# A change to a kernel

A Trainium2 kernel in raw Bass. Each change is traced through the code before it is run; then its result is given, and at the end why.

## The inputs

From the reference program:

~~~python
kernel_name = 'mk_xattn_ffn_d2_seqx_r8_b64c0d'
~~~

The reference program's inputs, by name, type and shape:

~~~text
x: float32 [16, 128, 256]
fside_S2_0: float32 [128]
ctx_2048: float32 [16, 128, 256]
L0_xattn_k: float32 [16, 256]
L0_ffn_W: float32 [256, 256]
L0_ffn_bias: float32 [256]
L0_ffn_rw1: float32 [64, 256]
L0_ffn_rb1: float32 [64]
L0_ffn_rw2: float32 [32, 64]
L0_ffn_rb2: float32 [32]
L0_ffn_A: float32 [16, 16, 256]
L0_ffn_B: float32 [16, 256, 16]
L0_ffn_gates: float32 [16]
L1_xattn_wq: float32 [256, 256]
L1_xattn_bq: float32 [256]
L1_xattn_wkv: float32 [512, 256]
L1_xattn_bkv: float32 [512]
L1_xattn_wp: float32 [256, 256]
L1_xattn_bp: float32 [256]
L1_ffn_router_w: float32 [32, 256]
L1_ffn_expert_bias: float32 [32]
L1_ffn_gate_w: float32 [32, 128, 256]
L1_ffn_up_w: float32 [32, 128, 256]
L1_ffn_down_w: float32 [32, 256, 128]
L1_ffn_shared_gate_w: float32 [128, 256]
L1_ffn_shared_up_w: float32 [128, 256]
L1_ffn_shared_down_w: float32 [256, 128]
~~~

## The kernel

This version passes the check below. Parts that the changes do not touch are left out, as marked.

~~~python
from contextlib import ExitStack
import numpy as np
import concourse.bass as bass
from concourse import mybir
F32 = mybir.dt.float32
BF16 = mybir.dt.bfloat16
U32 = mybir.dt.uint32
ALU = mybir.AluOpType
ACT = mybir.ActivationFunctionType
AX = mybir.AxisListType
NB = 16
NE = 32
GB = 4
MAGIC = 12582912.0
PACK = [("ident", 128), ("par", 2), ("cols", 4), ("rw1", 128), ("rw2", 16),
        ("W", 512), ("A", 512), ("B", 512), ("wk", 512), ("wv", 512), ("rw", 64)]
# ... lines 17 to 22 left out
ROWS = [("skip", 128), ("bias", 256), ("rb2", 16), ("gates", 16), ("bq", 256), ("bv", 256), ("bp", 256), ("eb", 32), ("iota", 32)]
# ... lines 24 to 29 left out
class Engine:
    def __init__(self, sem):
        self.sem, self.count, self.queue, self.seen = sem, 0, [], {}
    def _waits(self, waits):
        for w in waits:
            if w is None:
                continue
            if isinstance(w, list):
                self._waits(w)
                continue
            sem, val = w
            if self.seen.get(id(sem), 0) < val:
                self.seen[id(sem)] = val
                self.queue.append(lambda e, s=sem, v=val: e.wait_ge(s, v))
    def __call__(self, fn, *waits, inc=True):
        self._waits(waits)
        if not inc:
            self.queue.append(fn)
            return None
        self.count += 1
        self.queue.append(lambda e: fn(e).then_inc(self.sem, 1))
        return (self.sem, self.count)
    def dma(self, sem, out, in_, *waits):
        self._waits(waits)
        sem[1] += 16
        self.queue.append(lambda e: e.dma_start(out, in_).then_inc(sem[0], 16))
        return (sem[0], sem[1])
    def run(self, e):
# ... lines 58 to 73 stand in the diff
        def sb(name, shape, dt=F32):
            return ctx.enter_context(nc.sbuf_tensor(name, shape, dt))
        def sem(name):
            return ctx.enter_context(nc.semaphore(name))
        def dsem(name):
            return [sem(name), 0]
        def ring(name, shape, n, dt=F32):
            return Ring([sb(f"{name}{i}", shape, dt) for i in range(n)])
        PE, DVE, AC, PO, SP = (Engine(sem(n)) for n in ("s_pe", "s_dve", "s_act", "s_pool", "s_sp"))
        xs = sb("xs", [128, NB, 256])
        cT = sb("cT", [128, 2, NB, 128])
# ... lines 85 to 93 left out
        ident = P("ident")
        psum = Ring([ctx.enter_context(nc.psum_tensor(f"ps{i}", [128, 512], F32)) for i in range(6)])
        psO = Ring([ctx.enter_context(nc.psum_tensor(f"po{i}", [128, 512], F32)) for i in range(2)])
# ... lines 97 to 100 left out
        t_x, t_cT = [None] * 4, [None] * 4
        def load_group(g):
            s = slice(GB * g, GB * g + GB)
            t_x[g] = SP.dma(d_x[g], xs[:, s, :], xv[:, s, :])
# ... lines 105 to 114 left out
        half = sb("half", [128, NE])
# ... lines 116 to 122 left out
        c_eps = PO(lambda e: e.memset(epsc[:, :], 1e-5))
        c_ones = PO(lambda e: e.memset(ones[:, :], 1.0))
        c_idb = DVE(lambda e: e.tensor_copy(idb[:, :], ident), t_pk)
        cols = P("cols")
        c_nrb = DVE(lambda e: e.tensor_scalar(nrb1[:, :], cols[0:64, 1:2], -1.0, None, ALU.mult))
        c_bk = [DVE(lambda e, c=c: e.tensor_scalar(bkm[:, c, :], P("par"), cols[:, 2 + c:3 + c], None, ALU.mult))
                for c in range(2)]
# ... lines 130 to 149 stand in the diff
            return pi, p, t
        big = sb("big", [128, 2, 4096])
        wint = sb("wint", [128, 2, 2, 256], BF16)
        swb = sb("swb", [128, 2, 256])
        wtmp = big[:, 1, 1024:1536]
        wtb = big[:, 1, 1536:1792].bitcast(BF16)
        wsm = sb("wsm", [128, 8])
        wdg = big[:, 1, 1792:2048].rearrange("p (c n) -> p c n", c=2)
        t_wint = []
        t_qp = SP.dma(dsem("d_qp"), big[:, 1, 0:1024], a_qp)
        last = None
        for n in range(2):
            wv = big[:, 1, 512 * n:512 * n + 512].rearrange("p (c i) -> p c i", c=2)
            t = DVE(lambda e, wv=wv: e.tensor_reduce(wsm[:, 0:2], wv, AX.X, ALU.max, apply_absolute_value=True),
                    t_qp, last)
            t = DVE(lambda e: e.tensor_scalar(wsm[:, 2:4], wsm[:, 0:2], 1.0 / 127.0, 1e-8, ALU.mult, ALU.max), t)
            t = DVE(lambda e: e.reciprocal(wsm[:, 4:6], wsm[:, 2:4]), t)
            tt = []
            for c in range(2):
                s = slice(256 * c, 256 * c + 256)
                u = DVE(lambda e, wv=wv, c=c, s=s: e.tensor_scalar(wtmp[:, s], wv[:, c, :], wsm[:, 4 + c:5 + c], MAGIC,
                                                                ALU.mult, ALU.add), t)
                u = DVE(lambda e, s=s: e.tensor_scalar(wtb[:, s], wtmp[:, s], -MAGIC, None, ALU.add), u)
                u = DVE(lambda e, c=c: e.tensor_scalar(wdg[:, c, :], ident, wsm[:, 2 + c:3 + c], None, ALU.mult), t)
                tt.append(u)
            pi, p, w = psum.take()
            pb = p[:, :].bitcast(BF16)
            for c in range(2):
                for k in range(2):
                    o = 256 * k + 128 * c
                    u = PE(lambda e, o=o, c=c, k=k, pb=pb: e.transpose(pb[:, o:o + 128],
                           wtb[:, 256 * c + 128 * k:256 * c + 128 * k + 128], idb[:, :]), w, tt, c_idb)
            u2 = DVE(lambda e, n=n, pb=pb: e.tensor_copy(wint[:, n, :, :].rearrange("p a b -> p (a b)"), pb[:, 0:512]), u)
            psum.done(pi, u2)
            pi, p, w = psum.take()
            for c in range(2):
                u = PE(lambda e, c=c, p=p: e.matmul(p[:, 128 * c:128 * c + 128], ones[:, :], wdg[:, c, :],
                                               start=True, stop=True), w, tt, c_ones)
            u3 = DVE(lambda e, n=n, p=p: e.tensor_copy(swb[:, n, :], p[:, 0:256]), u)
            psum.done(pi, u3)
# ... lines 190 to 215 stand in the diff
                for c in range(2):
                    m = 128 * c + 64 * hh
                    i0 = vT[:, m:m + 64].rearrange("p (h i) -> p h i", h=8).unsqueeze(3).broadcast_to((128, 8, 8, 8))
                    i1 = cT[:, c, b, 64 * hh:64 * hh + 64].rearrange("p (h j) -> p h j", h=8).unsqueeze(2)\
                        .broadcast_to((128, 8, 8, 8))
                    o = kv[:, c, b % GB, :].rearrange("p (h i j) -> p h i j", h=8, i=8)
                    t = PO(lambda e, o=o, i0=i0, i1=i1: e.tensor_tensor(o, i0, i1, ALU.mult), te, wk, t_cT[g])
# ... lines 223 to 238 stand in the diff
                                                 s[:, c, :].unsqueeze(2).broadcast_to((128, 16, 8)), ALU.mult), t)
            s_r.done(si, t2)
            T["u", b] = (ui, u, t2)
# ... lines 242 to 250 stand in the diff
                po = p[:, :].rearrange("p (b h c) -> p b h c", b=GB, h=2)[:, :, h2, :]
                parts = [(0, 0)] if co == 0 else [(0, 1), (1, 0)]
                for n, (ci, d) in enumerate(parts):
                    last = h2 == 1 and n == len(parts) - 1
# ... lines 255 to 265 stand in the diff
            psum.done(pi, t)
            t = DVE(lambda e: e.tensor_reduce(AT[:, co, :, 16 * hp:16 * hp + 16].rearrange("p b (h j) -> p b h j", h=2),
                                              z[:, :].rearrange("p (b h i j) -> p b h j i", b=GB, h=2, i=8),
                                              AX.X, ALU.add), t, wa)
            z_r.done(zi, t)
            T["ATt", g] = t
        def A4(b):
            g = b // GB
            ai, AT, _ = T["AT", g]
            ui, u, tu = T["u", b]
# ... lines 276 to 283 stand in the diff
        xT_r = ring("xT", [128, 256], 4)
        hb_r = ring("hb", [64, 3, 128], 3)
        lg_r = ring("lg", [128, 80], 4)
        ix_r = ring("ix", [128, 8], 3, U32)
# ... lines 288 to 331 stand in the diff
            t = DVE(lambda e: e.tensor_scalar(c2, R("iota")[:, 0:16], ixf[:, 0:1], s[:, 0:1], ALU.is_equal, ALU.mult),
                    t, ti)
            t2 = DVE(lambda e: e.tensor_scalar(co, R("iota")[:, 0:16], ixf[:, 1:2], s[:, 1:2], ALU.is_equal, ALU.mult))
            t = DVE(lambda e: e.tensor_tensor(co, co, c2, ALU.add), t, t2)
            T["co", b] = (li, co, t)
# ... lines 337 to 363 stand in the diff
                   w, te, inc=False)
            for c in range(2):
                t = PE(lambda e, c=c: e.matmul(p[:, 0:256], wxT[:, 128 * c:128 * c + 128],
                                               P("B")[:, 256 * c:256 * c + 256], start=False, stop=(c == 1)),
# ... lines 368 to 373 stand in the diff
        xi_r = ring("xi", [128, 256], 2)
        xib_r = ring("xib", [128, 256], 2, BF16)
        xiT_r = ring("xiT", [128, 256], 2, BF16)
        q_r = ring("q", [128, 256], 2)
        qT_r = ring("qT", [128, 256], 3)
        kz_r = ring("kz", [128, 2, 2, 128], 3)
        v_r = ring("v", [128, 256], 3)
        sm_r = ring("sm", [128, 64], 4)
        P_r = ring("P", [128, 512], 3)
        PT_r = ring("PT", [128, 512], 3)
        o_r = ring("o", [128, 256], 2)
        def quantized(src, t, sc):
# ... lines 386 to 408 stand in the diff
            xiT_r.done(k, t)
# ... lines 410 to 422 stand in the diff
                                                            bias=bkm[:, o, m:m + 1], scale=P("par")[:, m:m + 1]),
# ... lines 424 to 453 stand in the diff
        def C2(b):
            ki, kz, tk_ = T["kz", b]
            vi, v, tv = T["v", b]
# ... lines 457 to 510 stand in the diff
                    t, tpv, w)
            psO.done(oi, t)
            T["o", b] = (i, o, t)
# ... lines 514 to 523 stand in the diff
            sm_r.done(si, t)
            t = DVE(lambda e: e.tensor_tensor(xs[:, b, :], xs[:, b, :], wt[:, :], ALU.add), t, T["xc", b])
            w_r.done(wi, t)
            T["xC", b] = t
        x4 = tk[:, :, :].rearrange("p h n -> p (h n)").rearrange("p (c b t) -> p c b t", c=2, b=NB)
# ... lines 529 to 544 stand in the diff
        sc, sb_, ra, rb, rc = (big[:, 0, 512 * i:512 * i + 512] for i in range(5))
        sc, sb_ = (v.rearrange("p (b e) -> p b e", e=NE) for v in (sc, sb_))
        m8 = sb("m8", [128, NB, 8])
        i8 = sb("i8", [128, NB, 8], U32)
        f8 = sb("f8", [128, NB, 8])
# ... lines 550 to 562 stand in the diff
            t = DVE(lambda e: e.reciprocal(B_, B_), t)
            t = DVE(lambda e: e.tensor_tensor(C_, C_, B_, ALU.mult), t, tl)
# ... lines 565 to 574 stand in the diff
                t1 = DVE(lambda e, b=b: e.max(m8[:, b, :], sb_[:, b, :]), t)
                t2 = DVE(lambda e, b=b: e.max_index(i8[:, b, :], m8[:, b, :], sb_[:, b, :]), t1)
            t = DVE(lambda e: e.tensor_copy(f8[:, :, :], i8[:, :, :]), t2)
            io = R("iota").unsqueeze(1).broadcast_to((128, NB, NE))
            A3_, B3_ = (v.rearrange("p (b e) -> p b e", e=NE) for v in (A_, B_))
            for k in range(4):
                o = A3_ if k == 0 else B3_
                t = DVE(lambda e, k=k, o=o: e.tensor_tensor(o, io, f8[:, :, k:k + 1].broadcast_to((128, NB, NE)),
                                                          ALU.is_equal), t)
                if k:
                    t = DVE(lambda e: e.tensor_tensor(A_, A_, B_, ALU.add), t)
            t = DVE(lambda e: e.tensor_tensor(A_, A_, S, ALU.mult), t)
            t = DVE(lambda e: e.tensor_reduce(den[:, 0, :], A3_, AX.X, ALU.add), t)
            t = DVE(lambda e: e.tensor_scalar(den[:, 0, :], den[:, 0, :], 1e-20, None, ALU.add), t)
            t = DVE(lambda e: e.reciprocal(den[:, 1, :], den[:, 0, :]), t)
            t = DVE(lambda e: e.tensor_tensor(pr[:, :, :], A3_, den[:, 1, :].unsqueeze(2).broadcast_to((128, NB, NE)),
                                              ALU.mult), t)
# ... lines 592 to 605 stand in the diff
                                                                 h[:, 128 * k:128 * k + 128], wd[:, :],
                                                                 start=True, stop=True), th, w, inc=(s == 1))
                    if q == 1:
                        hh_r.done(hi, t)
                    tl = []
# ... lines 611 to 685 stand in the diff
            o = cut[0]
            cut[0] += n
            return flat[:, 2560 + o:2560 + o + n]
# ... lines 689 to 702 stand in the diff
            to = SP.dma(d_out, ov[:, GB * g:GB * g + GB, :], xs[:, GB * g:GB * g + GB, :],
                        [T["acc", b] for b in range(GB * g, GB * g + GB)])
        SP._waits([to])
        block = ctx.enter_context(nc.Block())
        block.sync(SP.run)
        block.scalar(AC.run)
        block.gpsimd(PO.run)
        block.vector(DVE.run)
        block.tensor(PE.run)
def kernel(**inputs):
    import concourse.bacc as bacc
    from concourse.bass_utils import run_bass_kernel_spmd
    I = {k: np.asarray(v) for k, v in inputs.items()}
# ... lines 716 to 723 left out
    put("ident", np.eye(128, dtype=f))
# ... lines 725 to 734 left out
    put("wk", halves(I["L1_xattn_wkv"][:256].T))
    put("wv", halves(I["L1_xattn_wkv"][256:].T))
# ... lines 737 to 750 left out
    down = np.concatenate([I["L1_ffn_down_w"], I["L1_ffn_shared_down_w"][None]])
    gu = np.ascontiguousarray(np.concatenate([up(gate), up(upw)], 3))
    wd = np.ascontiguousarray(down.transpose(0, 2, 1))
    arrays = {"in_x": np.ascontiguousarray(I["x"]), "in_ctxT": ctxT, "in_tk": tk,
              "in_pack": pack, "in_qp": qp, "in_rows": rows, "in_gu": gu, "in_wd": wd}
    nc = bacc.Bacc("TRN2", target_bir_lowering=False, num_devices=1)
    args = [nc.dram_tensor(n, v.shape, mybir.dt.from_np(v.dtype), kind="ExternalInput").ap() for n, v in arrays.items()]
    args.append(nc.dram_tensor("out_0", (16, 128, 256), F32, kind="ExternalOutput").ap())
# ... lines 759 to 761 left out
~~~

## The check

Each version is built for the chip and then run in the instruction-level simulator with its race detector on. The run must end, and the outputs must be finite and agree with the reference within bounds. A version can fail by a data race, a semaphore race, a deadlock, NaN or inf, wrong values, a read of memory that it has not written, or a refusal by the build. The simulator fills memory that was never written with NaN and refuses most reads of bytes that still belong to an earlier tile.

## Change 1, to the kernel above

~~~diff
--- before.py
+++ after.py
@@ -58,16 +58,18 @@
         for fn in self.queue:
             fn(e)
 class Ring:
-    def __init__(self, slots):
-        self.slots, self.last, self.n = slots, [[] for _ in slots], 0
+    def __init__(self, slots, last=()):
+        self.slots = slots
+        self.free = [(i, list(last)) for i in range(len(slots))]
     def take(self):
-        i = self.n % len(self.slots)
-        self.n += 1
-        w, self.last[i] = self.last[i], None
-        assert w is not None
+        i, w = self.free.pop(0)
         return i, self.slots[i], w
+    def get(self):
+        while not self.free:
+            yield
+        return self.take()
     def done(self, i, *toks):
-        self.last[i] = list(toks)
+        self.free.append((i, list(toks)))
 def build(nc, a_x, a_ctxT, a_tk, a_pack, a_qp, a_rows, a_gu, a_wd, out):
     ctx = ExitStack()
     with ctx:
@@ -130,20 +132,22 @@
         c_lgb = DVE(lambda e: e.tensor_tensor(lgb[:, :], R("rb2"), R("gates"), ALU.add), t_rows)
         small = ring("small", [128, 16], 8)
         def norm(b, src_ready, out_ring):
-            si, st, w = small.take()
+            si, st, w = yield from small.get()
             stats = st[:, 0:6]
             mv = st[:, 6:8]
             rstd = st[:, 8:9]
             t = DVE(lambda e: e.bn_stats(stats, xs[:, b, :]), src_ready, w)
             t = DVE(lambda e: e.bn_aggr(mv, stats), t)
+            yield
             t = PO(lambda e: e.tensor_tensor(st[:, 9:10], mv[:, 1:2], epsc[:, :], ALU.add), t, c_eps)
             t = PO(lambda e: e.tensor_tensor(rstd, st[:, 9:10], nhalf[:, :], ALU.pow), t, c_nh)
-            i, o, w = out_ring.take()
+            i, o, w = yield from out_ring.get()
+            yield
             t = DVE(lambda e: e.tensor_scalar(o[:, :], xs[:, b, :], mv[:, 0:1], rstd, ALU.subtract, ALU.mult), t, w)
             small.done(si, t)
             return i, o, t
         def transposed(src, t_src):
-            pi, p, w = psum.take()
+            pi, p, w = yield from psum.get()
             for c in range(2):
                 t = PE(lambda e, c=c: e.transpose(p[:, 128 * c:128 * c + 128], src[:, 128 * c:128 * c + 128], ident),
                        t_src, w, t_pk, inc=(c == 1))
@@ -190,26 +194,40 @@
             last = [u, u2, u3]
             t_wint.append([u2, u3])
         T = {}
+        jobs = []
+        def spawn(job):
+            jobs.append(job)
+        def need(*key):
+            while key not in T:
+                yield
+        def run_jobs():
+            while jobs:
+                for job in list(jobs):
+                    try:
+                        next(job)
+                    except StopIteration:
+                        jobs.remove(job)
         xn_r = ring("xn", [128, 256], 3)
         vT_r = ring("vT", [128, 256], 9)
         kv_r = Ring([big[:, i, :].rearrange("p (c b n) -> p c b n", c=2, b=GB) for i in range(2)])
-        kv_r.last[1] = list(t_wint[0]) + list(t_wint[1])
+        kv_r.free[1] = (1, t_wint[0] + t_wint[1])
         z_r = ring("z", [128, 512], 3)
         AT_r = ring("AT", [128, 2, GB, 128], 2)
         u_r = ring("u", [128, 2, 128], 6)
         s_r = ring("s", [128, 2, 16], 2)
         w_r = ring("w", [128, 256], 2)
         def A1(b):
-            i, xn, t = norm(b, t_x[b // GB], xn_r)
-            pi, p, tp = transposed(xn, t)
+            i, xn, t = yield from norm(b, t_x[b // GB], xn_r)
+            pi, p, tp = yield from transposed(xn, t)
             xn_r.done(i, tp)
-            vi, vT, wv = vT_r.take()
+            vi, vT, wv = yield from vT_r.get()
+            yield
             te = AC(lambda e: e.activation(vT[:, :], p[:, 0:256], ACT.Copy), tp, wv)
             psum.done(pi, te)
             T["vT", b] = (vi, vT, te)
         def A2(g, hh, b0):
             if b0 == 0:
-                T["kv", g, hh] = kv_r.take()
+                T["kv", g, hh] = yield from kv_r.get()
             ki, kv, wk = T["kv", g, hh]
             for b in (GB * g + b0, GB * g + b0 + 1):
                 vi, vT, te = T["vT", b]
@@ -223,16 +241,18 @@
             T["kvt", g, hh] = t
         def A2s(b):
             vi, vT, te = T["vT", b]
-            ui, u, wu = u_r.take()
-            si, s, ws = s_r.take()
+            ui, u, wu = yield from u_r.get()
+            si, s, ws = yield from s_r.get()
             c3 = cT[:, :, b, :]
             v3 = vT[:, :].rearrange("p (c d) -> p c d", c=2)
             t = PO(lambda e: e.tensor_tensor(u[:, :, :], v3, c3, ALU.mult), te, wu, t_cT[b // GB])
             vT_r.done(vi, t)
             t = PO(lambda e: e.tensor_tensor(u[:, :, :], u[:, :, :],
                                              R("skip").unsqueeze(1).broadcast_to((128, 2, 128)), ALU.mult), t, t_rows)
+            yield
             t = DVE(lambda e: e.tensor_reduce(s[:, :, :], u[:, :, :].rearrange("p c (h i) -> p c h i", h=16),
                                               AX.X, ALU.add), t, ws)
+            yield
             for c in range(2):
                 t2 = PO(lambda e, c=c: e.tensor_tensor(u[:, c, :].rearrange("p (h j) -> p h j", h=16),
                                                  cT[:, c, b, :].rearrange("p (h j) -> p h j", h=16),
@@ -242,9 +262,9 @@
         def A3(g, hp, co):
             ki, kv, _ = T["kv", g, hp // 4]
             if hp == 0 and co == 0:
-                T["AT", g] = AT_r.take()
+                T["AT", g] = yield from AT_r.get()
             ai, AT, wa = T["AT", g]
-            pi, p, w = psum.take()
+            pi, p, w = yield from psum.get()
             for h2 in range(2):
                 h = 2 * hp + h2
                 hl = h % 8
@@ -255,11 +275,12 @@
                     t = PE(lambda e, h=h, hl=hl, ci=ci, d=d, po=po, n=n, L=len(parts): e.matmul(
                         po, tk[:, h, 128 * d:128 * d + 128], kv[:, ci, :, 64 * hl:64 * hl + 64],
                         start=(n == 0), stop=(n == L - 1)), w, T["kvt", g, hp // 4], t_tk, inc=last)
-            zi, z, wz = z_r.take()
+            zi, z, wz = yield from z_r.get()
             x1 = cT[:, co, GB * g:GB * g + GB, 16 * hp:16 * hp + 16].unsqueeze(3).broadcast_to((128, GB, 16, 8))
             if hp % 4 == 3 and co == 1:
                 kv_r.done(ki, t)
                 T["conv"] = t
+            yield
             t = DVE(lambda e: e.tensor_tensor(z[:, :].rearrange("p (b k j) -> p b k j", b=GB, k=16),
                                               p[:, :].rearrange("p (b k j) -> p b k j", b=GB, k=16), x1, ALU.mult),
                     t, wz)
@@ -276,8 +297,9 @@
             t = PO(lambda e: e.tensor_tensor(u[:, :, :], u[:, :, :], AT[:, :, b % GB, :], ALU.add), tu, T["ATt", g])
             if b % GB == GB - 1:
                 AT_r.done(ai, t)
-            pi, p, tp = transposed(u[:, :, :].rearrange("p c d -> p (c d)"), t)
+            pi, p, tp = yield from transposed(u[:, :, :].rearrange("p c d -> p (c d)"), t)
             u_r.done(ui, tp)
+            yield
             t = DVE(lambda e: e.tensor_tensor(xs[:, b, :], p[:, 0:256], xs[:, b, :], ALU.add), tp)
             psum.done(pi, t)
             T["xA", b] = t
@@ -288,44 +310,52 @@
         wx_r = ring("wx", [128, 256], 3)
         wxT_r = ring("wxT", [128, 256], 3)
         def B1(b):
-            i, xn, t = norm(b, T["xA", b], xn_r)
-            pi, p, tp = transposed(xn, t)
+            i, xn, t = yield from norm(b, T["xA", b], xn_r)
+            pi, p, tp = yield from transposed(xn, t)
             xn_r.done(i, tp)
-            vi, xT, wv = xT_r.take()
+            vi, xT, wv = yield from xT_r.get()
+            yield
             te = AC(lambda e: e.activation(xT[:, :], p[:, 0:256], ACT.Copy), tp, wv)
             psum.done(pi, te)
             T["xT", b] = (vi, xT, te)
+            yield
             T["xb", b] = PO(lambda e: e.tensor_tensor(xs[:, b, :], xs[:, b, :], R("bias"), ALU.add), t, t_rows)
         def B2(b):
             vi, xT, te = T["xT", b]
-            pi, p, w = psum.take()
+            pi, p, w = yield from psum.get()
             for c in range(2):
                 t = PE(lambda e, c=c: e.matmul(p[0:64, 0:128], P("rw1")[:, 64 * c:64 * c + 64],
                                                xT[:, 128 * c:128 * c + 128], start=(c == 0), stop=(c == 1)),
                        w, te, inc=(c == 1))
-            hi, hb, wh = hb_r.take()
+            hi, hb, wh = yield from hb_r.get()
+            yield
             t1 = AC(lambda e: e.activation(hb[:, 0, :], p[0:64, 0:128], ACT.Exp, bias=nrb1[:, :], scale=-1.0),
                     t, wh, c_nrb)
+            yield
             t1 = DVE(lambda e: e.tensor_scalar(hb[:, 1, :], hb[:, 0, :], 1.0, None, ALU.add), t1)
             t1 = DVE(lambda e: e.reciprocal(hb[:, 0, :], hb[:, 1, :]), t1)
             t1 = DVE(lambda e: e.scalar_tensor_tensor(out=hb[:, 2, :], in0=p[0:64, 0:128], scalar=cols[0:64, 1:2],
                                                       in1=hb[:, 0, :], op0=ALU.add, op1=ALU.mult), t1)
             psum.done(pi, t1)
-            pi, p2, w = psum.take()
+            pi, p2, w = yield from psum.get()
+            yield
             t = PE(lambda e: e.matmul(p2[:, 0:16], hb[:, 2, :], P("rw2")[0:64, :], start=True, stop=True), w, t1)
             hb_r.done(hi, t)
-            li, lg, wl = lg_r.take()
+            li, lg, wl = yield from lg_r.get()
             L, m8, e2, s, ixf, co = lg[:, 0:16], lg[:, 16:24], lg[:, 24:28], lg[:, 28:32], lg[:, 32:40], lg[:, 48:64]
             c2 = lg[:, 64:80]
+            yield
             t = DVE(lambda e: e.tensor_tensor(L, p2[:, 0:16], lgb[:, :], ALU.add), t, wl, c_lgb)
             psum.done(pi, t)
             t = DVE(lambda e: e.max(m8, L), t)
-            ii, ix, wi = ix_r.take()
+            ii, ix, wi = yield from ix_r.get()
             ti = DVE(lambda e: e.max_index(ix[:, :], m8, L), t, wi)
             ti = DVE(lambda e: e.tensor_copy(ixf, ix[:, :]), ti)
             ix_r.done(ii, ti)
             t = DVE(lambda e: e.tensor_tensor(e2[:, 0:1], m8[:, 1:2], m8[:, 0:1], ALU.subtract), t)
+            yield
             t = AC(lambda e: e.activation(e2[:, 1:2], e2[:, 0:1], ACT.Exp), t)
+            yield
             t = DVE(lambda e: e.tensor_scalar(e2[:, 2:3], e2[:, 1:2], 1.0, None, ALU.add), t)
             t = DVE(lambda e: e.reciprocal(s[:, 0:1], e2[:, 2:3]), t)
             t = DVE(lambda e: e.tensor_tensor(s[:, 1:2], s[:, 0:1], e2[:, 1:2], ALU.mult), t)
@@ -337,27 +367,29 @@
         def B3(b):
             vi, xT, te = T["xT", b]
             li, co, tc = T["co", b]
-            pi, p, w = psum.take()
+            pi, p, w = yield from psum.get()
             for c in range(2):
                 t = PE(lambda e, c=c: e.matmul(p[:, 0:256], xT[:, 128 * c:128 * c + 128],
                                                P("A")[:, 256 * c:256 * c + 256], start=(c == 0), stop=(c == 1)),
                        w, te, inc=(c == 1))
-            wi, wx, ww = wx_r.take()
+            wi, wx, ww = yield from wx_r.get()
+            yield
             t = DVE(lambda e: e.tensor_tensor(wx[:, :].rearrange("p (e r) -> p e r", e=16),
                                               p[:, 0:256].rearrange("p (e r) -> p e r", e=16),
                                               co.unsqueeze(2).broadcast_to((128, 16, 16)), ALU.mult), t, tc, ww)
             psum.done(pi, t)
             lg_r.done(li, t)
-            pi, p2, tp = transposed(wx, t)
+            pi, p2, tp = yield from transposed(wx, t)
             wx_r.done(wi, tp)
-            wj, wxT, ww = wxT_r.take()
+            wj, wxT, ww = yield from wxT_r.get()
+            yield
             t = AC(lambda e: e.activation(wxT[:, :], p2[:, 0:256], ACT.Copy), tp, ww)
             psum.done(pi, t)
             T["wxT", b] = (wj, wxT, t)
         def B4(b):
             vi, xT, te = T["xT", b]
             wj, wxT, tw = T["wxT", b]
-            pi, p, w = psum.take()
+            pi, p, w = yield from psum.get()
             for c in range(2):
                 PE(lambda e, c=c: e.matmul(p[:, 0:256], xT[:, 128 * c:128 * c + 128],
                                            P("W")[:, 256 * c:256 * c + 256], start=(c == 0), stop=False),
@@ -368,6 +400,7 @@
                        tw, inc=(c == 1))
             xT_r.done(vi, t)
             wxT_r.done(wj, t)
+            yield
             t = DVE(lambda e: e.tensor_tensor(xs[:, b, :], p[:, 0:256], xs[:, b, :], ALU.add), t, T["xb", b])
             psum.done(pi, t)
             T["xB", b] = t
@@ -386,23 +419,25 @@
             t = DVE(lambda e: e.tensor_reduce(sc[:, 0:1], src[:, :], AX.X, ALU.max, apply_absolute_value=True), t)
             t = DVE(lambda e: e.tensor_scalar(sc[:, 1:2], sc[:, 0:1], 1.0 / 127.0, 1e-8, ALU.mult, ALU.max), t)
             t = DVE(lambda e: e.reciprocal(sc[:, 2:3], sc[:, 1:2]), t)
-            i, xi, w = xi_r.take()
+            i, xi, w = yield from xi_r.get()
             t0 = DVE(lambda e: e.tensor_scalar(xi[:, :], src[:, :], sc[:, 2:3], MAGIC, ALU.mult, ALU.add), t, w)
-            j, xib, w = xib_r.take()
+            j, xib, w = yield from xib_r.get()
             t = DVE(lambda e: e.tensor_scalar(xib[:, :], xi[:, :], -MAGIC, None, ALU.add), t0, w)
             xi_r.done(i, t)
-            pi, p, w = psum.take()
+            pi, p, w = yield from psum.get()
             pb = p[:, :].bitcast(BF16)
+            yield
             for c in range(2):
                 t = PE(lambda e, c=c: e.transpose(pb[:, 128 * c:128 * c + 128], xib[:, 128 * c:128 * c + 128], idb[:, :]),
                        t, w, c_idb, inc=(c == 1)) or t
             xib_r.done(j, t)
-            k, xiT, w = xiT_r.take()
+            k, xiT, w = yield from xiT_r.get()
+            yield
             t = AC(lambda e: e.activation(xiT[:, :], pb[:, 0:256], ACT.Copy), t, w)
             psum.done(pi, t)
             return k, xiT, t, t0
         def int_product(k, xiT, t, n):
-            pi, p, w = psum.take()
+            pi, p, w = yield from psum.get()
             for c in range(2):
                 t = PE(lambda e, c=c: e.matmul(p[:, 0:256], xiT[:, 128 * c:128 * c + 128], wint[:, n, c, :],
                                                start=(c == 0), stop=(c == 1)), t, w, t_wint[n], inc=(c == 1)) or t
@@ -410,13 +445,14 @@
             return pi, p, t
         def C0(b):
             g = b // GB
-            pi, p, w = psum.take()
+            pi, p, w = yield from psum.get()
             for o in range(2):
                 for c in range(2):
                     t = PE(lambda e, c=c, o=o: e.matmul(
                         p[:, 128 * o:128 * o + 128], P("wk")[:, 256 * c + 128 * o:256 * c + 128 * o + 128],
                         cT[:, c, b, :], start=(c == 0), stop=(c == 1)), w, t_cT[g], t_pk, inc=(c == 1))
-            ki, kz, wk = kz_r.take()
+            ki, kz, wk = yield from kz_r.get()
+            yield
             for o in range(2):
                 for m in range(2):
                     t2 = AC(lambda e, o=o, m=m: e.activation(kz[:, o, m, :], p[:, 128 * o:128 * o + 128], ACT.Identity,
@@ -424,30 +460,36 @@
                             t, wk, c_bk)
             psum.done(pi, t2)
             T["kz", b] = (ki, kz, t2)
-            pi, p2, w = psum.take()
+            pi, p2, w = yield from psum.get()
+            yield
             for c in range(2):
                 t = PE(lambda e, c=c: e.matmul(p2[:, 0:256], cT[:, c, b, :], P("wv")[:, 256 * c:256 * c + 256],
                                                start=(c == 0), stop=(c == 1)), w, inc=(c == 1))
-            vi, v, wv = v_r.take()
+            vi, v, wv = yield from v_r.get()
+            yield
             t = DVE(lambda e: e.tensor_tensor(v[:, :], p2[:, 0:256], R("bv"), ALU.add), t, wv, t_rows)
             psum.done(pi, t)
             T["v", b] = (vi, v, t)
         def C1(b):
-            i, xn, t = norm(b, T["xB", b], xn_r)
+            i, xn, t = yield from norm(b, T["xB", b], xn_r)
+            yield
             T["xc", b] = PO(lambda e: e.tensor_tensor(xs[:, b, :], xs[:, b, :], R("bp"), ALU.add), t, t_rows)
-            si, sm, ws = sm_r.take()
+            si, sm, ws = yield from sm_r.get()
             T["sm", b] = (si, sm)
-            k, xiT, t, t0 = quantized(xn, [t] + ws, sm)
+            k, xiT, t, t0 = yield from quantized(xn, [t] + ws, sm)
             xn_r.done(i, t0)
-            pi, p, t = int_product(k, xiT, t, 0)
-            qi, q, wq = q_r.take()
+            pi, p, t = yield from int_product(k, xiT, t, 0)
+            qi, q, wq = yield from q_r.get()
+            yield
             t = DVE(lambda e: e.scalar_tensor_tensor(out=q[:, :], in0=p[:, 0:256], scalar=sm[:, 1:2], in1=swb[:, 0, :],
                                                      op0=ALU.mult, op1=ALU.mult), t, wq)
             psum.done(pi, t)
+            yield
             t = PO(lambda e: e.tensor_tensor(q[:, :], q[:, :], R("bq"), ALU.add), t)
-            pi, p2, tp = transposed(q, t)
+            pi, p2, tp = yield from transposed(q, t)
             q_r.done(qi, tp)
-            qj, qT, w = qT_r.take()
+            qj, qT, w = yield from qT_r.get()
+            yield
             t = AC(lambda e: e.activation(qT[:, :], p2[:, 0:256], ACT.Copy, scale=0.25), tp, w)
             psum.done(pi, t)
             T["qT", b] = (qj, qT, t)
@@ -457,54 +499,60 @@
             qj, qT, tq = T["qT", b]
             si, sm = T["sm", b]
             mx, sums = sm[:, 4:20].rearrange("p (g k) -> p g k", g=4), sm[:, 20:36]
-            oi, po, wo = psO.take()
+            oi, po, wo = yield from psO.get()
             T["po", b] = (oi, po)
-            def pv(g, Pi, PTi, PTt, tt):
+            def unit(g):
+                pi, p, w = yield from psum.get()
+                r = slice(32 * g, 32 * g + 32)
+                for c in range(2):
+                    t = PE(lambda e, c=c: e.matmul(
+                        p[:, 256 * c:256 * c + 256], qT[r, 128 * c:128 * c + 128],
+                        kz[r, c, :, :].rearrange("p a b -> p (a b)"), start=True, stop=True),
+                        w, tq, tk_, inc=(c == 1))
+                yield
+                t = DVE(lambda e: e.tensor_reduce(mx[:, g, :], p[:, :].rearrange("p (k m) -> p k m", k=4),
+                                                  AX.X, ALU.max, negate=True), t)
+                Pi, Pt, w = yield from P_r.get()
+                yield
+                for k in range(4):
+                    h = 8 * (k // 2) + 2 * g + k % 2
+                    t2 = AC(lambda e, k=k, h=h: e.activation(
+                        Pt[:, 128 * k:128 * k + 128], p[:, 128 * k:128 * k + 128], ACT.Exp, bias=mx[:, g, k:k + 1],
+                        accum_out=sums[:, h:h + 1]), t, w)
+                psum.done(pi, t2)
+                pi, p2, w = yield from psum.get()
+                yield
+                for k in range(4):
+                    t = PE(lambda e, k=k: e.transpose(p2[:, 128 * k:128 * k + 128],
+                                                      Pt[:, 128 * k:128 * k + 128], ident), t2, w, inc=(k == 3))
+                P_r.done(Pi, t)
+                PTi, PTt, w = yield from PT_r.get()
+                yield
+                if g % 2:
+                    t = AC(lambda e: e.activation(PTt[:, :], p2[:, :], ACT.Copy), t, w)
+                else:
+                    t = DVE(lambda e: e.tensor_copy(PTt[:, :], p2[:, :]), t, w)
+                psum.done(pi, t)
+                yield
                 for k in range(4):
                     h = 8 * (k // 2) + 2 * g + k % 2
                     tpv = PE(lambda e, k=k, h=h: e.matmul(po[:, 16 * h:16 * h + 16], PTt[:, 128 * k:128 * k + 128],
                                                           v[:, 16 * h:16 * h + 16], start=True, stop=True),
-                             tt, tv, wo, inc=(k == 3))
+                             t, tv, wo, inc=(k == 3))
                 PT_r.done(PTi, tpv)
-                return tpv
-            pend = None
+                T["unit", b, g] = (t2, tpv)
             for g in range(4):
-                pi, p, w = psum.take()
-                r = slice(32 * g, 32 * g + 32)
-                for c in range(2):
-                    t = PE(lambda e, c=c, r=r, p=p: e.matmul(
-                        p[:, 256 * c:256 * c + 256], qT[r, 128 * c:128 * c + 128],
-                        kz[r, c, :, :].rearrange("p a b -> p (a b)"), start=True, stop=True),
-                        w, tq, tk_, inc=(c == 1))
-                t = DVE(lambda e, g=g, p=p: e.tensor_reduce(mx[:, g, :], p[:, :].rearrange("p (k m) -> p k m", k=4),
-                                                       AX.X, ALU.max, negate=True), t)
-                Pi, Pt, w = P_r.take()
-                for k in range(4):
-                    h = 8 * (k // 2) + 2 * g + k % 2
-                    t2 = AC(lambda e, g=g, p=p, k=k, h=h, Pt=Pt: e.activation(
-                        Pt[:, 128 * k:128 * k + 128], p[:, 128 * k:128 * k + 128], ACT.Exp, bias=mx[:, g, k:k + 1],
-                        accum_out=sums[:, h:h + 1]), t, w)
-                psum.done(pi, t2)
-                if pend is not None:
-                    pv(*pend)
-                pi, p, w = psum.take()
-                for k in range(4):
-                    t = PE(lambda e, k=k, p=p, Pt=Pt: e.transpose(p[:, 128 * k:128 * k + 128],
-                                                             Pt[:, 128 * k:128 * k + 128], ident), t2, w, inc=(k == 3))
-                P_r.done(Pi, t)
-                PTi, PTt, w = PT_r.take()
-                if g % 2:
-                    t = AC(lambda e, p=p, PTt=PTt: e.activation(PTt[:, :], p[:, :], ACT.Copy), t, w)
-                else:
-                    t = DVE(lambda e, p=p, PTt=PTt: e.tensor_copy(PTt[:, :], p[:, :]), t, w)
-                psum.done(pi, t)
-                pend = (g, Pi, PTi, PTt, t)
-            qT_r.done(qj, t)
-            kz_r.done(ki, t)
-            tpv = pv(*pend)
+                spawn(unit(g))
+                yield
+            for g in range(4):
+                yield from need("unit", b, g)
+            t2 = max((T["unit", b, g][0] for g in range(4)), key=lambda t: t[1])
+            tpv = max((T["unit", b, g][1] for g in range(4)), key=lambda t: t[1])
+            qT_r.done(qj, tpv)
+            kz_r.done(ki, tpv)
             v_r.done(vi, tpv)
             t = DVE(lambda e: e.reciprocal(sm[:, 36:52], sums), t2)
-            i, o, w = o_r.take()
+            i, o, w = yield from o_r.get()
             t = DVE(lambda e: e.tensor_tensor(o[:, :].rearrange("p (h d) -> p h d", h=16),
                                               po[:, 0:256].rearrange("p (h d) -> p h d", h=16),
                                               sm[:, 36:52].unsqueeze(2).broadcast_to((128, 16, 16)), ALU.mult),
@@ -514,10 +562,11 @@
         def C3(b):
             i, o, t = T["o", b]
             si, sm = T["sm", b]
-            k, xiT, t, t0 = quantized(o, t, sm)
+            k, xiT, t, t0 = yield from quantized(o, t, sm)
             o_r.done(i, t0)
-            pi, p, t = int_product(k, xiT, t, 1)
-            wi, wt, w = w_r.take()
+            pi, p, t = yield from int_product(k, xiT, t, 1)
+            wi, wt, w = yield from w_r.get()
+            yield
             t = DVE(lambda e: e.scalar_tensor_tensor(out=wt[:, :], in0=p[:, 0:256], scalar=sm[:, 1:2], in1=swb[:, 1, :],
                                                      op0=ALU.mult, op1=ALU.mult), t, w)
             psum.done(pi, t)
@@ -529,16 +578,19 @@
         lg4 = sb("lg4", [128, NB, NE])
         T["x4"] = []
         def D1(b):
-            i, xn, t = norm(b, T["xC", b], xn_r)
-            pi, p, tp = transposed(xn, t)
+            i, xn, t = yield from norm(b, T["xC", b], xn_r)
+            pi, p, tp = yield from transposed(xn, t)
             xn_r.done(i, tp)
+            yield
             te = AC(lambda e: e.activation(x4[:, :, b, :], p[:, 0:256].rearrange("p (c t) -> p c t", c=2), ACT.Copy), tp)
             psum.done(pi, te)
             T["x4"] = [te]
-            pi, p2, w = psum.take()
+            pi, p2, w = yield from psum.get()
+            yield
             for c in range(2):
                 t = PE(lambda e, c=c: e.matmul(p2[:, 0:32], x4[:, c, b, :], P("rw")[:, 32 * c:32 * c + 32],
                                                start=(c == 0), stop=(c == 1)), w, te, inc=(c == 1))
+            yield
             t = DVE(lambda e: e.tensor_copy(lg4[:, b, :], p2[:, 0:32]), t)
             psum.done(pi, t)
             T["lg4"] = t
@@ -550,13 +602,17 @@
         den = sb("den", [128, 2, NB])
         pr = sb("pr", [128, NB, NE])
         def D2():
+            yield
             L = lg4[:, :, :].rearrange("p b e -> p (b e)")
             S = sc[:, :, :].rearrange("p b e -> p (b e)")
             A_, B_, C_ = ra, rb, rc
             t = AC(lambda e: e.activation(A_, L, ACT.Abs), T["lg4"], T["conv"])
             t = AC(lambda e: e.activation(A_, A_, ACT.Exp, scale=-1.0), t)
+            yield
             t = DVE(lambda e: e.tensor_scalar(B_, A_, 1.0, None, ALU.add), t)
+            yield
             tl = AC(lambda e: e.activation(C_, B_, ACT.Ln), t)
+            yield
             t = DVE(lambda e: e.tensor_scalar(B_, B_, -1.0, None, ALU.add), tl)
             t2 = DVE(lambda e: e.tensor_scalar(S, B_, 0.0, None, ALU.is_equal), t)
             t = DVE(lambda e: e.tensor_scalar(B_, B_, 1e-30, None, ALU.max), t2)
@@ -565,10 +621,12 @@
             t = DVE(lambda e: e.tensor_tensor(C_, C_, S, ALU.add), t)
             t = DVE(lambda e: e.tensor_tensor(C_, C_, A_, ALU.mult), t)
             t = DVE(lambda e: e.scalar_tensor_tensor(out=A_, in0=L, scalar=0.0, in1=C_, op0=ALU.max, op1=ALU.add), t)
+            yield
             t = PO(lambda e: e.tensor_tensor(S.rearrange("p (b e) -> p b e", e=NE),
                                              A_.rearrange("p (b e) -> p b e", e=NE),
                                              half[:, :].unsqueeze(1).broadcast_to((128, NB, NE)), ALU.pow), t, c_h)
             ts = t
+            yield
             t = DVE(lambda e: e.tensor_tensor(sb_[:, :, :], sc[:, :, :],
                                               R("eb").unsqueeze(1).broadcast_to((128, NB, NE)), ALU.add), t)
             for b in range(NB):
@@ -592,14 +650,14 @@
             T["pr"] = t
         d_gu = [dsem(f"d_gu{i}") for i in range(3)]
         def D3(e_):
-            gi, gu, wg = gu_r.take()
-            wi, wd, ww = wd_r.take()
+            gi, gu, wg = yield from gu_r.get()
+            wi, wd, ww = yield from wd_r.get()
             SP.dma(d_gu[gi], gu[:, :, :], a_gu[e_], wg)
             tw = SP.dma(d_gu[gi], wd[:, :], a_wd[e_], ww)
             pend = None
             def down(n, hi, h, th):
                 for q in range(2):
-                    pi, p, w = psum.take()
+                    pi, p, w = yield from psum.get()
                     for s in range(2):
                         k = 2 * q + s
                         t = PE(lambda e, k=k, s=s, p=p: e.matmul(p[:, 256 * s:256 * s + 256],
@@ -611,75 +669,95 @@
                     for s in range(2):
                         b = 4 * n + 2 * q + s
                         sl = 1.0 if e_ == NE else pr[:, b, e_:e_ + 1]
+                        yield
                         T["acc", b] = DVE(lambda e, s=s, b=b, p=p, sl=sl: e.scalar_tensor_tensor(
                             out=xs[:, b, :], in0=p[:, 256 * s:256 * s + 256], scalar=sl, in1=xs[:, b, :],
                             op0=ALU.mult, op1=ALU.add), t, T["pr"], T.get(("acc", b)))
                     psum.done(pi, T["acc", b])
                 return t
             for n in range(4):
-                pg, g, w1 = psum.take()
-                pu, u, w2 = psum.take()
+                pg, g, w1 = yield from psum.get()
+                pu, u, w2 = yield from psum.get()
+                yield
                 for m, (dst, w) in enumerate(((g, w1), (u, w2))):
                     for c in range(2):
                         t = PE(lambda e, m=m, dst=dst, c=c, n=n: e.matmul(
                             dst[:, :], gu[:, c, 128 * m:128 * m + 128],
                             x4[:, c, 4 * n:4 * n + 4, :].rearrange("p b t -> p (b t)"),
                             start=(c == 0), stop=(c == 1)), w, tw, T["x4"], inc=(c == 1))
-                ci, gc, w = gc_r.take()
+                ci, gc, w = yield from gc_r.get()
+                yield
                 t1 = DVE(lambda e, gc=gc, g=g: e.tensor_scalar(gc[:, :], g[:, :], 7.0, -7.0, ALU.min, ALU.max), t, w)
                 psum.done(pg, t1)
-                cj, uc, w = uc_r.take()
+                cj, uc, w = yield from uc_r.get()
                 t2 = DVE(lambda e, uc=uc, u=u: e.tensor_scalar(uc[:, :], u[:, :], 7.0, -7.0, ALU.min, ALU.max), t, w)
                 psum.done(pu, t2)
-                ei, eg, w = eg_r.take()
+                ei, eg, w = yield from eg_r.get()
+                yield
                 t3 = AC(lambda e, eg=eg, gc=gc: e.activation(eg[:, 0, :], gc[:, :], ACT.Exp, scale=-1.0), t1, w)
                 t3 = AC(lambda e, eg=eg: e.activation(eg[:, 0, :], eg[:, 0, :], ACT.Identity, bias=1.0), t3)
+                yield
                 t4 = PO(lambda e, uc=uc, gc=gc: e.tensor_tensor(uc[:, :], uc[:, :], gc[:, :], ALU.mult), t2)
                 gc_r.done(ci, t4, t3)
+                yield
                 t3 = DVE(lambda e, eg=eg: e.reciprocal(eg[:, 1, :], eg[:, 0, :]), t3)
-                hi, h, w = hh_r.take()
+                hi, h, w = yield from hh_r.get()
                 th = DVE(lambda e, eg=eg, uc=uc, h=h: e.tensor_tensor(h[:, :], uc[:, :], eg[:, 1, :], ALU.mult),
                          t3, t4, w)
                 uc_r.done(cj, th)
                 eg_r.done(ei, th)
                 if pend:
-                    down(*pend)
+                    yield from down(*pend)
                 pend = (n, hi, h, th)
-            tl = down(*pend)
+            tl = yield from down(*pend)
             gu_r.done(gi, tl)
             wd_r.done(wi, tl)
-        for b in range(6):
-            A1(b)
-        A2(0, 0, 0)
-        A2(0, 0, 2)
-        lag = {"A4": 0, "B1": 1, "B2": 2, "B3": 3, "B4": 4, "C1": 5, "C2": 6, "C3": 7, "D1": 8}
-        fns = {"A4": A4, "B1": B1, "B2": B2, "B3": B3, "B4": B4, "C1": C1, "C2": C2, "C3": C3, "D1": D1}
-        late = []
-        for s in range(NB + GB + 8):
-            if s < NB:
-                g, q = s // GB, s % GB
-                if q < 2:
-                    A2(g, 1, 2 * q)
-                elif g < 3:
-                    A2(g + 1, 0, 2 * (q - 2))
-                A2s(s)
-                if s + 6 < NB:
-                    A1(s + 6)
-            for name in reversed(list(lag)):
-                b = s - GB - lag[name]
-                if 0 <= b < NB:
-                    if name == "C1":
-                        C0(b)
-                    if name == "D1" and s < NB:
-                        late.append(b)
-                        continue
-                    while name == "D1" and late:
-                        D1(late.pop(0))
-                    fns[name](b)
-            if s < NB:
-                for n in range(4):
-                    k = 4 * q + n
-                    A3(g, k // 2, k % 2)
+        def front():
+            for b in range(NB):
+                yield from A1(b)
+        def products():
+            for g in range(NB // GB):
+                for hh in range(2):
+                    for b0 in (0, 2):
+                        yield from need("vT", GB * g + b0 + 1)
+                        yield from A2(g, hh, b0)
+                        yield
+        def skips():
+            for b in range(NB):
+                yield from need("kvt", b // GB, 1)
+                yield from A2s(b)
+        def conv():
+            for g in range(NB // GB):
+                for hp in range(8):
+                    yield from need("kvt", g, hp // 4)
+                    for co in range(2):
+                        yield from A3(g, hp, co)
+                        for _ in range(PACE if g else 0):
+                            yield
+                T["ATdone", g] = True
+        def keys():
+            for b in range(NB):
+                yield from C0(b)
+        def router():
+            for b in range(NB):
+                yield from need("xC", b)
+                yield from need("ATdone", NB // GB - 1)
+                yield from D1(b)
+        def tiles(n):
+            for b in range(n, NB, NT):
+                yield from need("ATdone", b // GB)
+                yield from need("u", b)
+                for f in (A4, B1, B2, B3, B4, C1):
+                    yield from f(b)
+                yield from need("v", b)
+                for f in (C2, C3):
+                    yield from f(b)
+        PACE, NT = 3, 4
+        for n in range(NT):
+            spawn(tiles(n))
+        for job in (conv, products, skips, front, keys, router):
+            spawn(job())
+        run_jobs()
         cut = [0]
         flat = big[:, :, :].rearrange("p a n -> p (a n)")
         def carve(n):
@@ -689,14 +767,18 @@
         gu_r = Ring([carve(512).rearrange("p (c n) -> p c n", c=2) for _ in range(3)])
         wd_r = Ring([carve(256) for _ in range(3)])
         for r_ in (gu_r, wd_r):
-            r_.last = [list(kv_r.last[0]) + list(kv_r.last[1]) for _ in range(3)]
+            r_.free = [(i, [T["conv"]]) for i in range(3)]
         gc_r = Ring([carve(512) for _ in range(2)])
         uc_r = Ring([carve(512) for _ in range(2)])
         eg_r = ring("eg", [128, 2, 512], 2)
         hh_r = Ring([carve(512) for _ in range(2)])
-        D2()
-        for e_ in [NE] + list(range(NE)):
-            D3(e_)
+        def experts():
+            for e_ in [NE] + list(range(NE)):
+                yield from D3(e_)
+        spawn(D2())
+        run_jobs()
+        spawn(experts())
+        run_jobs()
         d_out = dsem("d_out")
         ov = out.rearrange("b d l -> d b l")
         for g in range(4):
~~~

### Trace

1. The hunks in order.
 - `Ring`: round-robin slots become a FIFO list `free` of (slot, tokens), plus a polling `get()`.
 - `norm`, `transposed`, A1: generators with yields; `small`, `xn`, `vT` and psum slots.
 - Scheduler: `jobs`, `spawn`, `need`, `run_jobs`; `kv_r.free[1]` seeded with the `t_wint` tokens.
 - A2, A2s, A3, A4: generators; kv, u, s, AT, z rings and psum.
 - B1 to B4, `quantized`, `int_product`, C0, C1: the same treatment.
 - C2: four spawned `unit(g)` jobs in place of `pv`/`pend`; psO, P, PT, psum.
 - C3, D1, D2, D3: generators.
 - Driver: the fixed lag table becomes the jobs `front`, `products`, `skips`, `conv`, `keys`, `router` and four `tiles`.
 - The carved rings `gu_r` and `wd_r` start with `[T["conv"]]`; D2 and `experts` run after the main jobs.

2. `Ring`. `take` pops the oldest free pair, and `done` appends the slot with its tokens. Tokens travel with the slot, so reuse still waits for the tokens given to `done`. `kv_r.free[1] = (1, t_wint[0] + t_wint[1])` replaces position 1, which is slot 1 while nothing has been taken. `_waits` flattens lists. This closes.

3. Do the deferred lambdas see rebound names? In `unit`, the two banks are now `p` and `p2`, `g` is a parameter, and `k`, `h`, `c` are defaults. `r`, `Pt` and `PTt` are bound once per generator. B2 and C0 likewise use `p` and `p2`. D3 rebinds names over `n`, but its lambdas bind the varying values as defaults. No wrong capture appears here.

4. Can the rings lock each other while the program is built? A `unit` holding a P slot needs a second bank, but `psum.done(pi, t2)` immediately precedes `psum.get()` with no yield between, so the freed bank is at hand. PT holders need no further slot. B2, B3, `quantized` followed by `int_product`, and C0 have the same done-then-get shape. Long waits holding a bank are `front` on vT, `keys` on kz or v, and a tile on qT (three slots, four tiles): about three of six banks. No cycle is found.

5. C2 tokens. `t2` values are all ACT counts and `tpv` values all PE counts, so `max` by `t[1]` picks the latest. The reciprocal of `sums` waits on the last exp, and qT and kz are released on the last PV matmul. The Trainium skill states that matmuls complete in program order on TensorE, so earlier score matmuls are covered as well.

6. D1 writes `x4`, a view of `tk`. The router does `need("ATdone", NB // GB - 1)` before D1, so D1's transpose is queued on PE after every convolution matmul. The ACT write waits on `tp`, the token of that transpose. PE completion order closes it.

7. The hand-over from products to convolution. A2 ends, outside its loop over two batches, with `T["kvt", g, hh] = t`. `products` calls it twice per half: `for b0 in (0, 2): ... yield from A2(g, hh, b0)`, then `yield`. Each call therefore writes the key; the first leaves the token of batches 0 and 1 only. `conv` does `need("kvt", g, hp // 4)`, and `need` tests only `key not in T`. The old driver issued `A2(0, 0, 0)` and `A2(0, 0, 2)` before any A3. Question: can `conv` pass between the two calls?

8. Run it by hand. The job order per pass is tiles 0-3, `conv`, `products`, `skips`, `front`, `keys`, `router`. Let `front` set vT for b=1 in pass r-1. In the same resume it starts A1(2), emits bn_stats and bn_aggr, and yields.
 - Pass r: `conv` finds no key. `products` finds vT 1, takes kv slot 0 (both slots free), emits the PO products for b=0 and 1, sets `kvt` (0,0), yields. `front` emits the Pool operations of norm(2), takes an xn slot and yields.
 - Pass r+1: `conv` runs before `products` and finds the key. A3(0, 0, 0) gets a bank: `front` holds none now, `keys` at most one, and tiles still wait on `ATdone`. The matmul is appended, waiting on `w`, the first-half token and `t_tk`. `products` stops in `need("vT", 3)`. `front` then emits the normalisation and transposes of batch 2.
 With three yields per A1, vT 2 appears at pass r+2 and vT 3 at r+5, so the second half is emitted at r+6.

9. What the matmul reads: `kv[:, ci, :, 64 * hl:64 * hl + 64]`, all four batches. Slot 0 is `big[:, 0, :]`; for ci=0 batch b occupies columns 512b to 512b+511. Columns 0-63 and 512-575 are written; columns 1024-1087 and 1536-1599 belong to batches 2 and 3. Has anything else written them? The weight staging uses only `big[:, 1, ...]`, and the `sc` and `ra` views and the carved rings serve later phases. Nothing has written them.

10. Could a late `t_tk` let Pool finish first? The batch 2 and 3 products wait on `te` of their vT tiles, which wait on PE transposes. Batch 2's transposes enter the PE queue in pass r+1 after this matmul, and batch 3's still later. PE is held at the matmul's wait, so those transposes cannot go past it. The read therefore precedes the writes on every timing. In that first instance the later Pool write is even ordered after the read, through PE and ACT, so what meets it first is unwritten memory, filled with NaN.

11. Following trips. With no pace for g=0, `conv` emits about one A3 per pass, r+1 to r+6, all with the stale first-half token. Batch 3's transposes are queued at r+4, so the A3 matmuls of r+5 and r+6 come after them on PE. The Pool writes of the second half wait only for those transposes and the ACT copy, so these matmul reads are unordered against the writes: a data race too, but later. The same early key recurs at each half of each group.

12. Remaining places. `skips` uses the key (g,1) early as well, but A2s(0) and A2s(1) need only vT 0 and 1, and their two yields each let `products` emit its second call before batch 2 is released. The carved rings `gu_r` and `wd_r` start from `T["conv"]`, a PE token covering the last kv reader by PE order. D3 is a single job and takes its banks in sequence. No nearer fault appears.

13. Weighing. The first fault met is the A3(0, 0, 0) matmul reading the never-written batch 2 and 3 columns of kv slot 0, certain on every schedule. The race of step 11 comes later in PE order. A report as NaN would be a consequence of the same read. The forecast is failure by a read of memory never written, with a report as NaN or as a race the alternatives.

Verdict before the run: it reads memory that it has not written, or goes out of bounds (chance of passing: 4 in 100).

### Result

The version read memory that it had not written, or went out of bounds.

~~~text
RuntimeError: Attempt to read data for sbuf tensor big (id: 27) accessed memory that's partially uninitialized
~~~

## Trying a fix

Steps 7 to 9 found this: tensor `big` is partially uninitialized because `T["kvt", g, hh] = t` publishes a half-filled kv slot. Only the `b0 == 2` call may publish. The same slip frees AT at batch 3 of a group, although the tiles may reach A4 out of order; counting four uses cures that.

~~~diff
--- before.py
+++ after.py
@@ -239,5 +239,6 @@
                     o = kv[:, c, b % GB, :].rearrange("p (h i j) -> p h i j", h=8, i=8)
                     t = PO(lambda e, o=o, i0=i0, i1=i1: e.tensor_tensor(o, i0, i1, ALU.mult), te, wk, t_cT[g])
-            T["kvt", g, hh] = t
+            if b0 == 2:
+                T["kvt", g, hh] = t
         def A2s(b):
             vi, vT, te = T["vT", b]
@@ -296,5 +297,6 @@
             ui, u, tu = T["u", b]
             t = PO(lambda e: e.tensor_tensor(u[:, :, :], u[:, :, :], AT[:, :, b % GB, :], ALU.add), tu, T["ATt", g])
-            if b % GB == GB - 1:
+            T["used", g] = T.get(("used", g), 0) + 1
+            if T["used", g] == GB:
                 AT_r.done(ai, t)
             pi, p, tp = yield from transposed(u[:, :, :].rearrange("p c d -> p (c d)"), t)
~~~

`conv` and `skips` now see the key only after all four batches are queued, and the stored Pool token follows the first half too. The AT slot returns with the Pool token queued last. Neither wait closes a cycle: the second A2 call needs no new kv slot, and the nine vT slots hold a whole group. The remaining risk is a build-time lock over rings or banks, or a race hidden so far; both look unlikely. Chance of passing: 84 in 100.

The patched version passed the check.

The run confirms that the build finishes and the read of unwritten bytes is gone; the patched version was not run on a chip. The `b0 == 2` line cures the fault and gives up only the start of `conv` and `skips` on a half-filled half. The `T["used", g]` count guards a different case, a slot freed before its last reader is queued. No run tested it alone, and none showed the tiles reaching `A4` out of order.

## Why change 1 failed

The rule that decides comes from the code: `need` tests only that a key exists, so a key must stand for every write its reader needs. The passing kernel had the same assignment, but its driver issued `A2(0, 0, 0)` and `A2(0, 0, 2)` before any `A3`, so the later token replaced the first. A chip would also be harmed (not run): it would multiply leftover SBUF bytes.

The trace in hindsight. Steps 7 to 10 reached the cause. The pass counts hold: vT 3 at r+5, second half at r+6, batch 3's transposes at r+4. Step 11's "recurs at each half of each group" is too broad: recounted without stalls, key (0,1) is set at r+7 and refreshed at r+8, while `conv` asks for it at r+9. Its race at r+5 and r+6 follows from the code but was not run; the patched version, with the key set after the second call, does not have it. Step 11 also ties all second-half writes to batch 3's transposes: batch 2's products come first on Pool and wait only for batch 2's transposes, queued at r+1, so they are already unordered against the `A3` matmuls of r+2 to r+6. Step 4 found no lock over the rings, and the runs bear it out: both versions were built.

To carry over. When a fixed issue order becomes jobs that poll for a key, check that the reader cannot pass before the last write it needs is queued: set the key only then, or let the reader ask for every part. A key overwritten by several partial producers can let the reader through after the first.
